# A change to a kernel

A Trainium2 kernel in raw Bass. Each change is traced through the code before it is run; then its result is given, and at the end why.

## The inputs

From the reference program:

~~~python
kernel_name = 'mk_gnn_preln_d4_gnn_r8_22ed6f'
~~~

The reference program's inputs, by name, type and shape:

~~~text
x: float32 [6250, 64]
src: int32 [200000]
dst: int32 [200000]
edge_attr_16: float32 [200000, 16]
edge_attr_8: float32 [200000, 8]
edge_weight: float32 [200000]
L0_gnn_W: float32 [3, 64, 64]
L0_gnn_b: float32 [3, 64]
L1_gnn_W1: float32 [64, 80]
L1_gnn_W2: float32 [64, 64]
L1_gnn_att_l: float32 [64]
L1_gnn_att_r: float32 [64]
L1_gnn_bias: float32 [64]
L1_gnn_ln_gamma: float32 [64]
L1_gnn_ln_beta: float32 [64]
L2_gnn_W1: float32 [136, 64]
L2_gnn_b1: float32 [64]
L2_gnn_W2: float32 [64, 64]
L2_gnn_b2: float32 [64]
L3_gnn_W: float32 [64, 64]
L3_gnn_attn_l: float32 [64]
L3_gnn_attn_r: float32 [64]
L3_gnn_bias: float32 [64]
~~~

## The kernel

This version passes the check below. Parts that the changes do not touch are left out, as marked.

~~~python
import math
from contextlib import ExitStack
import numpy as np
import concourse.bass as bass
from concourse import mybir
F32 = mybir.dt.float32
I32 = mybir.dt.int32
ALU = mybir.AluOpType
ACT = mybir.ActivationFunctionType
AX = mybir.AxisListType
P = 128
N_NODES = 6250
N_EDGES = 200000
D = 64
LAYERS = 3
D16, D8 = 16, 8
T = -(-N_NODES // P)
TP = -(-T // 4) * 4
NB = T + 1
KC = -(-N_EDGES // (P * 32)) * 32
SLAB = 16
GE = 2 * P
NG = -(-((N_EDGES + T * (GE - 1)) // GE) // 8) * 8
PACK = 40
NS = 1680
SCHED = 7
PAY = 32
NO_DST = 8192
W_AT, SRC_AT, DST_AT, E16_AT, E8_AT = 0, 1, 2, 3, 19
ROW = D + 1
ITER = NG // 8
PASSES = 6
MMS = LAYERS + 4
BIG = 2.0 ** 100
MAX_NORM = 1.0 - 0.004
ATANH_MAX = math.atanh(MAX_NORM)
LN_EPS = 1e-5
assert NS % PACK == 0 and (NS // PACK) % 2 == 0 and KC % (2 * SLAB) == 0
assert NS * P >= NG * GE + P * KC - N_EDGES + GE and P * SCHED >= NG + 8
C_ID, C_TRI, C_IOTA, C_ONE, C_BIN, C_GRP = 0, P, 2 * P, 3 * P, 4 * P, 4 * P + NB
C_ALL = C_GRP + SCHED
B_GCN, B_BIAS, B_GAMMA, B_BETA, B_B1, B_B2, B_BIAS3 = 0, 3, 4, 5, 6, 7, 8
N_ROWS = 9
def need(eng, sem, value):
    if isinstance(value, int) and value <= 0:
        return
    eng.wait_ge(sem, value)
class Own:
    def __init__(self, eng, sem):
        self.eng, self.sem, self.n = eng, sem, 0
    def wait(self):
        need(self.eng, self.sem, self.n)
    def count(self, instruction):
        instruction.then_inc(self.sem, 1)
        self.n = self.n + 1
    def then(self, instruction):
        self.count(instruction)
def build(nc, d, out):
    with ExitStack() as ctx:
        def sb(name, shape, dt=F32):
            return ctx.enter_context(nc.sbuf_tensor(name, shape, dt))
        def sem(name):
            return ctx.enter_context(nc.semaphore(name))
        X = sb("X", [P, TP, D])
        U = sb("U", [P, TP, D])
        Y = sb("Y", [P, TP, ROW])
        Z = sb("Z", [P, TP, D])
        ACC = sb("ACC", [P, TP, ROW])
        small = {n: sb("n_" + n, [P, TP]) for n in
                 ("arg", "res", "r", "q", "a", "b", "c", "e", "er", "negmax")}
        W = sb("W", [P, NS])
        DL = sb("DL", [P, NS])
        SRC = sb("SRC", [P, NS], I32)
        EAV = sb("EAV", [P, NS])
        EA8 = sb("EA8", [P, NS, D8])
# ... lines 76 to 91 left out
        before = sb("before", [P, SCHED, T])
        sched_f = sb("sched_f", [P, SCHED])
        sched_i = sb("sched_i", [P, SCHED], I32)
        sched = sb("sched", [1, P * SCHED + 8], I32)
        const = sb("const", [P, C_ALL])
        ident, tri = const[:, C_ID:C_ID + P], const[:, C_TRI:C_TRI + P]
        iota, ones = const[:, C_IOTA:C_IOTA + P], const[:, C_ONE:C_ONE + P]
        bins, groups = const[:, C_BIN:C_BIN + NB], const[:, C_GRP:C_GRP + SCHED]
        big_ident = sb("big_ident", [P, P])
        neg_big = sb("neg_big", [1, P])
        rows = sb("rows", [P, N_ROWS, D])
        W0T = sb("W0T", [D, LAYERS, D])
        W1_1 = sb("W1_1", [D, D + D16])
# ... lines 105 to 107 left out
        WE = sb("WE", [2 * D8, 2, D])
# ... lines 109 to 113 left out
        HB = sb("HB", [P, LAYERS, D])
# ... lines 115 to 117 left out
        ut = sb("ut", [D, 4 * P])
        idx = sb("idx", [P, 2, 8], I32)
        G = sb("G", [P, 16, ROW])
        OH = sb("OH", [P, 4, 2, P])
        EL = sb("EL", [P, 4, 2])
        E8S = sb("E8S", [P, 4, 2 * D8])
        small_ring = {n: sb("r_" + n, [P, 4]) for n in ("negm", "dm", "corr", "gm", "a1", "a2", "b1", "b2")}
        UX = sb("UX", [P, 2, GE])
        PX = sb("PX", [P, 2, GE])
        ZR = sb("ZR", [P, 2, 2, ROW])
        E8T = sb("E8T", [2 * D8, 2, P])
        bank = [ctx.enter_context(nc.psum_tensor(f"bank{i}", [P, 512], F32)) for i in range(8)]
        ps_x = [bank[0], bank[1]]
        ps_e = [bank[2], bank[3]]
        ps_a = [bank[4], bank[5]]
        ps_t = [bank[6], bank[7]]
        packed = nc.dram_tensor("packed", (P, NS, PAY), F32).ap()
        packed_rows = packed.rearrange("p s c -> (p s) c")
        table = nc.dram_tensor("table", (P * TP, ROW), F32).ap()
        sched_d = nc.dram_tensor("sched_d", (P * SCHED,), I32).ap()
        s_const, s_w, s_x, s_dst = sem("s_const"), sem("s_w"), sem("s_x"), sem("s_dst")
        fill_made, filled = sem("fill_made"), sem("filled")
        dve_done = sem("dve_done")
        counted, prefixes = sem("counted"), sem("prefixes")
        sched_made, sched_stored, sched_loaded = sem("sched_made"), sem("sched_stored"), sem("sched_loaded")
# ... lines 143 to 147 left out
        w_small, w_folded = sem("w_small"), sem("w_folded")
# ... lines 149 to 155 left out
        oh_ready, el_ready, x_ready = sem("oh_ready"), sem("el_ready"), sem("x_ready")
        b_done, shift_ready, w_done, p_ready = sem("b_done"), sem("shift_ready"), sem("w_done"), sem("p_ready")
        pe_ready, zr_ready, agg_ready, acc_done = sem("pe_ready"), sem("zr_ready"), sem("agg_ready"), sem("acc_done")
        t_ready, oht_ready, pre_ready, r_ready = sem("t_ready"), sem("oht_ready"), sem("pre_ready"), sem("r_ready")
        out_made, out_stored = sem("out_made"), sem("out_stored")
        GCN, ATT, MLP = "gcn", "att", "mlp"
        PLAN = [(GCN, 0), (GCN, NG), (GCN, 2 * NG), (ATT, 0), (MLP, 0), (ATT, NG)]
        SLOPES = {3: 0.01, 5: 0.2}
        def steps(eng, body, lag):
            for u in range(8):
                body(u, 0)
            with eng.Fori(1, ITER) as i:
                body(None, i)
            for u in range(lag):
                body(u, ITER)
        block = ctx.enter_context(nc.Block())
        @block.sync
        def _(sp):
# ... lines 174 to 192 left out
            sp.wait_ge(sched_made, 2)
            sp.dma_start(sched_d.rearrange("(p j) -> p j", p=P), sched_i[:, :]).then_inc(sched_stored, 16)
            sp.wait_ge(sched_stored, 16)
            sp.dma_start(sched[0:1, 4:4 + P * SCHED], sched_d.rearrange("(a n) -> a n", a=1)).then_inc(sched_loaded, 16)
            sp.wait_ge(pos_made, 1)
            for h in range(2):
                sp.dma_start(slab[:, h, :, :], d["payload"][:, h * SLAB:(h + 1) * SLAB, :]).then_inc(slab_in[h], 16)
                sp.dma_start(slab_pos[:, h, :], pos[:, h * SLAB:(h + 1) * SLAB]).then_inc(slab_in[h], 16)
            with sp.Fori(1, KC // (2 * SLAB)) as i:
                for h in range(2):
                    sp.wait_ge(scattered[h], i * (16 * SLAB))
                    at = i * (2 * SLAB) + h * SLAB
                    sp.dma_start(slab[:, h, :, :], d["payload"][:, bass.ds(at, SLAB), :]).then_inc(slab_in[h], 16)
                    sp.dma_start(slab_pos[:, h, :], pos[:, bass.ds(at, SLAB)]).then_inc(slab_in[h], 16)
            for h in range(2):
                sp.wait_ge(scattered[h], KC // (2 * SLAB) * 16 * SLAB)
# ... lines 209 to 262 left out
        def _(v):
# ... lines 264 to 266 left out
            def ask(instruction):
                instruction.then_inc(fn_arg, 1)
                asked[0] += 1
                v.wait_ge(fn_res, asked[0])
            def nodes(tile):
                return tile[:, :]
            def wide(tile):
                return tile[:, :].unsqueeze(2).to_broadcast([P, TP, D])
            def row_of(r):
                return rows[:, r, :].unsqueeze(1).to_broadcast([P, TP, D])
            A, R = small["arg"], small["res"]
            def reduce64(to, what):
                own.wait()
                own.count(v.tensor_reduce(to, what, AX.X, ALU.add))
            def tt(to, a, b, op):
                own.wait()
                own.count(v.tensor_tensor(to, a, b, op))
            def ts(to, a, s1, s2, op0, op1=ALU.bypass):
                own.wait()
                own.count(v.tensor_scalar(to, a, s1, s2, op0, op1))
            def stt(to, a, s, b, op0, op1):
                own.wait()
                own.count(v.scalar_tensor_tensor(to, a, s, b, op0, op1))
            def recip(to, a):
                own.wait()
                own.count(v.reciprocal(to, a))
            def move(to, a):
                return v.tensor_scalar(to, a, 1.0, None, ALU.mult)
            own.count(v.memset(y_flat[:, 0:PACK * PAY], 0.0))
            own.wait()
            v.memset(fill[:, :, DST_AT:DST_AT + 1].bitcast(I32), NO_DST).then_inc(fill_made, 1)
            v.memset(WE[:, :, :], 0.0).then_inc(fill_made, 1)
            own.count(v.memset(X[:, T:TP, :], 0.0))
            own.count(v.memset(sched[:, :], 0))
            own.count(v.memset(neg_big[:, :], -BIG))
            own.count(v.memset(rank, -1.0))
            v.wait_ge(s_const, 16)
            own.count(v.tensor_scalar(big_ident[:, :], ident, BIG, None, ALU.mult))
            v.wait_ge(s_dst, 16)
            own.count(v.tensor_scalar(pos_hi, dst_raw, 7, None, ALU.logical_shift_right))
            own.wait()
# ... lines 308 to 400 left out
            def norm_to(to, what):
                tt(Z[:, :, :], what, what, ALU.mult)
                reduce64(nodes(A), Z[:, :, :])
                own.wait()
                ask(v.tensor_scalar(nodes(A), nodes(A), 1e-30, None, ALU.max))
                own.count(v.tensor_copy(to, nodes(R)))
# ... lines 407 to 416 left out
            def layer_input():
                standardize(U[:, :, :], X[:, :, :])
                ts(U[:, :, :], U[:, :, :], 0.0, None, ALU.max)
            def node_product(src_step, widths):
                own.wait()
                src_step().then_inc(mm_src, 1)
                m = mm_asked[0]
                mm_asked[0] += 1
                n = widths[-1][1]
                got = ps_t[1][:, 0:4 * n].rearrange("p (t c) -> p t c", t=4)
                def part(i):
                    v.wait_ge(y_ready, i + (13 * m + 1))
                    for a, b, to in widths[:-1]:
                        own.count(move(to[:, bass.ds(i * 4, 4), :], got[:, :, a:b]))
                    a, b, to = widths[-1]
                    move(to[:, bass.ds(i * 4, 4), :], got[:, :, a:b]).then_inc(y_copied, 1)
                k, at = len(widths) - 1, own.n
                with v.Fori(0, TP // 4) as i:
                    part(i)
                own.n = at + k * (TP // 4)
                own.wait()
                v.wait_ge(y_copied, 13 * (m + 1))
            def nop_u():
                return v.tensor_copy(small["c"][:, 0:1], small["r"][:, 0:1])
            def clear_sums():
                own.wait()
                own.count(v.memset(ACC[:, :, :], 0.0))
                own.count(v.memset(nodes(small["negmax"]), 2.0 ** 90))
                own.wait()
            def tiles_of(i, tregs):
                v.load(tregs, sched[0:1, bass.ds(i * 8, 12)] if not isinstance(i, int) else sched[0:1, i * 8:i * 8 + 12])
                return [v.snap(r, min_val=0, max_val=T - 1) for r in tregs]
            def run_pass(n, tregs):
                kind, kb = PLAN[n]
                gb = n * NG
                att = kind == ATT
                slope = SLOPES.get(n)
                sr = small_ring
                def one_hot(g, q, r):
                    need(v, agg_ready, g + (gb - 3))
                    if kind == GCN:
                        for c in range(2):
                            at = bass.ds(g * 2 + c, 1)
                            o = v.tensor_scalar(OH[:, r, c, :], iota, DL[:, at], W[:, at], ALU.is_equal, ALU.mult)
                        o.then_inc(oh_ready, 1)
                        return
                    at = bass.ds(g * 2, 2)
                    v.tensor_tensor(OH[:, r, :, :], iota.unsqueeze(1).to_broadcast([P, 2, P]),
                                    DL[:, at].unsqueeze(2).to_broadcast([P, 2, P]), ALU.is_equal).then_inc(oh_ready, 1)
                    if kind == MLP:
                        move(E8S[:, r, :], EA8[:, at, :].rearrange("p s c -> p (s c)")).then_inc(el_ready, 1)
                        return
                    need_rows(g, q)
                    el = G[:, 2 * q:2 * q + 2, D]
                    if n == 3:
                        v.tensor_tensor(EL[:, r, :], el, EAV[:, at], ALU.add).then_inc(el_ready, 1)
                    else:
                        v.tensor_copy(EL[:, r, :], el).then_inc(el_ready, 1)
                def need_rows(g, q):
                    v.wait_ge(gathered[q], (g - q) * 4 + (32 * (n * ITER + 1)))
                def shift(g, r, t, m0):
                    at = bass.ds(t, 1)
                    v.wait_ge(x_ready, g + (kb + 1))
                    v.tensor_reduce(sr["gm"][:, r:r + 1], ps_x[r % 2][:, 0:GE], AX.X, ALU.max).then_inc(b_done, 1)
                    v.wait_ge(b_done, m0 + 1)
                    v.tensor_scalar(sr["a1"][:, r:r + 1], small["er"][:, at], sr["gm"][:, r:r + 1], -1.0,
                                    ALU.add, ALU.mult).then_inc(b_done, 1)
                    v.wait_ge(b_done, m0 + 2)
                    v.scalar_tensor_tensor(sr["a2"][:, r:r + 1], sr["a1"][:, r:r + 1], slope, sr["a1"][:, r:r + 1],
                                           ALU.mult, ALU.min).then_inc(b_done, 1)
                    v.wait_ge(b_done, m0 + 3)
                    v.tensor_tensor(sr["negm"][:, r:r + 1], small["negmax"][:, at], sr["a2"][:, r:r + 1],
                                    ALU.min).then_inc(b_done, 1)
                    v.wait_ge(b_done, m0 + 4)
                    v.tensor_tensor(sr["dm"][:, r:r + 1], sr["negm"][:, r:r + 1], small["negmax"][:, at],
                                    ALU.subtract).then_inc(b_done, 1)
                    v.tensor_tensor(sr["b1"][:, r:r + 1], sr["negm"][:, r:r + 1], small["er"][:, at],
                                    ALU.add).then_inc(b_done, 1)
                    v.scalar_tensor_tensor(sr["b2"][:, r:r + 1], small["er"][:, at], slope, sr["negm"][:, r:r + 1],
                                           ALU.mult, ALU.add).then_inc(b_done, 1)
                    v.wait_ge(b_done, m0 + 7)
                    move(small["negmax"][:, at], sr["negm"][:, r:r + 1]).then_inc(shift_ready, 1)
                def weigh(g, q, r):
                    v.wait_ge(pe_ready, g + (kb + 1))
                    need(v, agg_ready, g + (gb - 1))
                    p = ZR[:, r % 2, :, D]
                    v.tensor_reduce(p, ps_e[r % 2][:, 0:4].rearrange("p (k c) -> p c k", k=2), AX.X, ALU.max).then_inc(w_done, 1)
                    v.wait_ge(w_done, g + (kb + 1))
                    v.tensor_tensor(ZR[:, r % 2, :, 0:D], G[:, 2 * q:2 * q + 2, 0:D],
                                    p.unsqueeze(2).to_broadcast([P, 2, D]), ALU.mult).then_inc(zr_ready, 1)
                def add_up(g, r, t):
                    v.wait_ge(agg_ready, g + (gb + 1))
                    need(v, acc_done, g + gb)
                    acc = ACC[:, bass.ds(t, 1), :].rearrange("p a c -> p (a c)")
                    if not att:
                        w = D if kind == GCN else ROW
                        v.tensor_tensor(acc[:, 0:w], acc[:, 0:w], ps_a[r % 2][:, 0:w], ALU.add).then_inc(acc_done, 1)
                        return
                    v.wait_ge(p_ready, g + (kb + 1))
                    v.scalar_tensor_tensor(acc, acc, sr["corr"][:, r:r + 1], ps_a[r % 2][:, 0:ROW],
                                           ALU.mult, ALU.add).then_inc(acc_done, 1)
                lag = {GCN: 1, ATT: 3, MLP: 3}[kind]
                def step(u, i, t):
                    def live(back):
                        return not isinstance(i, int) or 0 <= 8 * i + u - back < NG
                    g = i * 8 + u
                    if live(0):
                        one_hot(g, u, u % 4)
                    if att and live(1):
                        m0 = (i * 8 + u) * 7 + (kb - 1) * 7
                        need(v, shift_ready, g + (kb - 1))
                        shift(g - 1, (u - 1) % 4, t[u - 1 + 4], m0)
                    if att and live(2):
                        weigh(g - 2, (u - 2) % 8, (u - 2) % 4)
                    if live(lag):
                        add_up(g - lag, (u - lag) % 4, t[u - lag + 4])
                def body(u, i):
                    if u is None:
                        t = tiles_of(i, tregs)
                        for u in range(8):
                            step(u, i, t)
                    else:
                        if u == 0:
                            body.t = tiles_of(i, tregs)
                        step(u, i, body.t)
                clear_sums()
                steps(v, body, lag)
                v.wait_ge(acc_done, gb + NG)
            v.wait_ge(sched_loaded, 16)
            v.wait_ge(s_x, 16)
            tregs = [v.alloc_register(f"tile{j}") for j in range(12)]
            layer_input()
            q_, r_, a_, b_, c_, e_ = (nodes(small[k]) for k in ("q", "r", "a", "b", "c", "e"))
            norm_to(r_, U[:, :, :])
# ... lines 551 to 655 left out
        def _(a):
            served = [0]
            A, R = small["arg"], small["res"]
            def serve(func, to, arg, scale=1.0):
                served[0] += 1
                a.wait_ge(fn_arg, served[0])
                a.activation(to, arg, func, scale=scale).then_inc(fn_res, 1)
            def nodes_fn(func):
                serve(func, R[:, :], A[:, :])
            def node_product(m):
                def part(i):
                    need(a, tr_ready, i + 13 * m)
                    src = U[:, bass.ds(i * 4, 4), :] if not isinstance(i, int) else U[:, i * 4:i * 4 + 4, :]
                    a.activation(st[:, :, :], src, ACT.Copy).then_inc(st_ready, 1)
                    a.wait_ge(tr_ready, i + (13 * m + 1))
                    need(a, y_ready, i + 13 * m)
                    a.activation(ut[:, :], ps_t[0][0:D, :], ACT.Copy).then_inc(ut_ready, 1)
                a.wait_ge(mm_src, m + 1)
                part(0)
                with a.Fori(1, TP // 4) as i:
                    part(i)
            def att_pass(n):
                kb = PLAN[n][1]
                sr = small_ring
                def scores(g, r):
                    a.wait_ge(x_ready, g + (kb + 1))
                    a.wait_ge(shift_ready, g + (kb + 1))
                    need(a, pe_ready, g + (kb - 1))
                    need(a, acc_done, g + (n * NG - 3))
                    x = ps_x[r % 2][:, 0:GE]
                    a.activation(PX[:, r % 2, :], x, ACT.Exp, bias=sr["b1"][:, r:r + 1])
                    a.activation(UX[:, r % 2, :], x, ACT.Exp, bias=sr["b2"][:, r:r + 1], scale=SLOPES[n])
                    a.activation(sr["corr"][:, r:r + 1], sr["dm"][:, r:r + 1], ACT.Exp).then_inc(p_ready, 1)
                def body(u, i):
                    for u in range(8) if u is None else [u]:
                        if not isinstance(i, int) or 0 <= 8 * i + u - 1 < NG:
                            scores(i * 8 + (u - 1), (u - 1) % 4)
                steps(a, body, 1)
            def mlp_pass(n):
                kb = PLAN[n][1]
                def transposed(g, r):
                    a.wait_ge(t_ready, g + (kb + 1))
                    need(a, pre_ready, g + (kb - 1))
                    a.activation(UX[:, r % 2, :], ps_x[r % 2][:, 0:GE], ACT.Copy)
                    a.activation(E8T[:, r % 2, :], ps_t[r % 2][0:2 * D8, 0:P], ACT.Copy).then_inc(oht_ready, 1)
                def relu(g, r):
                    a.wait_ge(pre_ready, g + (kb + 1))
                    need(a, agg_ready, g + (n * NG - 1))
                    a.activation(ZR[:, r % 2, :, 0:D], ps_e[r % 2][:, 0:2 * D].rearrange("p (s c) -> p s c", s=2),
                                 ACT.Relu).then_inc(r_ready, 1)
                def body(u, i):
                    for u in range(8) if u is None else [u]:
                        if not isinstance(i, int) or 0 <= 8 * i + u - 1 < NG:
                            transposed(i * 8 + (u - 1), (u - 1) % 4)
                        if not isinstance(i, int) or 0 <= 8 * i + u - 2 < NG:
                            relu(i * 8 + (u - 2), (u - 2) % 4)
                steps(a, body, 2)
            serve(ACT.Sqrt, hb_small["r"][:, :], hb_small["arg"][:, :])
            serve(ACT.Tanh, hb_small["t"][:, :], hb_small["norm"][:, :])
            nodes_fn(ACT.Sqrt)
# ... lines 716 to 737 left out
        def _(pe):
# ... lines 739 to 744 left out
            pe.matmul(ps_x[1][:, 8:8 + D16], att_l[:, :].to_broadcast([D, P]), W1_1[:, D:D + D16], start=True, stop=True)
            pe.matmul(ps_x[1][0:D, 32:34], W3T[:, :], att3[:, :], start=True, stop=True).then_inc(w_small, 1)
            def node_product(m, weight, n):
                def part(i):
                    pe.wait_ge(st_ready, i + (13 * m + 1))
                    need(pe, ut_ready, i + 13 * m)
                    for k in range(4):
                        o = pe.matmul(ps_t[0][0:D, k * P:(k + 1) * P], st[:, k, :], ident, start=True, stop=True)
                    o.then_inc(tr_ready, 1)
                    pe.wait_ge(ut_ready, i + (13 * m + 1))
                    need(pe, y_copied, i + 13 * m)
                    for k in range(4):
                        o = pe.matmul(ps_t[1][:, k * n:(k + 1) * n], ut[:, k * P:(k + 1) * P], weight,
                                      start=True, stop=True)
                    o.then_inc(y_ready, 1)
                part(0)
                with pe.Fori(1, TP // 4) as i:
                    part(i)
            def sums(g, r, n, parts, w):
                need(pe, acc_done, g + (n * NG - 1))
                for c in range(2):
                    o = pe.matmul(ps_a[r % 2][:, 0:w], OH[:, r, c, :], parts[c], start=c == 0, stop=c == 1)
                o.then_inc(agg_ready, 1)
            def need_rows(g, q, n):
                pe.wait_ge(gathered[q], (g - q) * 4 + (32 * (n * ITER + 1)))
            def gcn_pass(n):
                def body(u, i):
                    for u in range(8) if u is None else [u]:
                        g = i * 8 + u
                        pe.wait_ge(oh_ready, g + (n * NG + 1))
                        need_rows(g, u, n)
                        sums(g, u % 4, n, [G[:, 2 * u + c, 0:D] for c in range(2)], D)
                steps(pe, body, 0)
            def att_pass(n):
                kb = PLAN[n][1]
                eb = {3: 0, 5: 2 * NG}[n]
                def matrix(g, r):
                    pe.wait_ge(oh_ready, g + (n * NG + 1))
                    pe.wait_ge(el_ready, g + (eb + 1))
                    need(pe, p_ready, g + (kb - 1))
                    for c in range(2):
                        x = ps_x[r % 2][:, c * P:(c + 1) * P]
                        pe.matmul(x, OH[:, r, c, :], big_ident[:, :], start=True, stop=False)
                        pe.matmul(x, ones[0:1, :], neg_big[:, :], start=False, stop=False)
                        o = pe.matmul(x, EL[:, r, c:c + 1].to_broadcast([P, P]), ident, start=False, stop=True)
                    o.then_inc(x_ready, 1)
                def probs(g, r):
                    pe.wait_ge(p_ready, g + (kb + 1))
                    need(pe, zr_ready, g + (kb - 1))
                    for k, e in enumerate((PX, UX)):
                        for c in range(2):
                            o = pe.matmul(ps_e[r % 2][:, 2 * k + c:2 * k + c + 1], e[:, r % 2, c * P:(c + 1) * P],
                                          ones[:, 0:1], start=True, stop=True)
                    o.then_inc(pe_ready, 1)
                def step(u, i):
                    def live(back):
                        return not isinstance(i, int) or 0 <= 8 * i + u - back < NG
                    g = i * 8 + u
                    if live(0):
                        matrix(g, u % 4)
                    if live(1):
                        probs(g - 1, (u - 1) % 4)
                    if live(2):
                        r = (u - 2) % 4
                        pe.wait_ge(zr_ready, g + (kb - 1))
                        sums(g - 2, r, n, [ZR[:, r % 2, c, :] for c in range(2)], ROW)
                def body(u, i):
                    for u in range(8) if u is None else [u]:
                        step(u, i)
                steps(pe, body, 2)
            def mlp_pass(n, tregs):
                kb = PLAN[n][1]
                eb = NG
                def transposes(g, r):
                    pe.wait_ge(oh_ready, g + (n * NG + 1))
                    pe.wait_ge(el_ready, g + (eb + 1))
                    need(pe, oht_ready, g + (kb - 1))
                    for c in range(2):
                        pe.transpose(ps_x[r % 2][:, c * P:(c + 1) * P], OH[:, r, c, :], ident)
                    pe.transpose(ps_t[r % 2][0:2 * D8, 0:P], E8S[:, r, :], ident).then_inc(t_ready, 1)
                def hidden(g, q, r, t):
                    pe.wait_ge(oht_ready, g + (kb + 1))
                    need_rows(g, q, n)
                    need(pe, r_ready, g + (kb - 1))
                    for c in range(2):
                        e = ps_e[r % 2][:, c * D:(c + 1) * D]
                        pe.matmul(e, UX[:, r % 2, c * P:(c + 1) * P],
                                  Z[:, bass.ds(t, 1), :].rearrange("p a c -> p (a c)"), start=True, stop=False)
                        pe.matmul(e, E8T[:, r % 2, :], WE[:, c, :], start=False, stop=False)
                        o = pe.matmul(e, ident, G[:, 2 * q + c, 0:D], start=False, stop=True)
                    o.then_inc(pre_ready, 1)
                def step(u, i, t):
                    def live(back):
                        return not isinstance(i, int) or 0 <= 8 * i + u - back < NG
                    g = i * 8 + u
                    if live(0):
                        transposes(g, u % 4)
                    if live(1):
                        hidden(g - 1, (u - 1) % 8, (u - 1) % 4, t[u + 3])
                    if live(2):
                        r = (u - 2) % 4
                        pe.wait_ge(r_ready, g + (kb - 1))
                        sums(g - 2, r, n, [ZR[:, r % 2, c, :] for c in range(2)], ROW)
                def tiles_of(i):
                    pe.load(tregs, sched[0:1, bass.ds(i * 8, 12)] if not isinstance(i, int) else sched[0:1, i * 8:i * 8 + 12])
                    return [pe.snap(r, min_val=0, max_val=T - 1) for r in tregs]
                def body(u, i):
                    if u is None:
                        t = tiles_of(i)
                        for u in range(8):
                            step(u, i, t)
                    else:
                        if u == 0:
                            body.t = tiles_of(i)
                        step(u, i, body.t)
                steps(pe, body, 2)
            pe.wait_ge(sched_loaded, 16)
            tregs = [pe.alloc_register(f"tile{j}") for j in range(12)]
            for layer in range(LAYERS):
                node_product(layer, W0T[:, layer, :], D)
                gcn_pass(layer)
# ... lines 866 to 872 left out
def constants():
    c = np.zeros((P, C_ALL), np.float32)
    c[:, C_ID:C_ID + P] = np.eye(P)
    c[:, C_TRI:C_TRI + P] = np.triu(np.ones((P, P)), 1)
    c[:, C_IOTA:C_IOTA + P] = np.arange(P)
    c[:, C_ONE:C_ONE + P] = 1.0
    c[:, C_BIN:C_BIN + NB] = np.arange(NB)
    c[:, C_GRP:C_GRP + SCHED] = np.arange(P * SCHED).reshape(P, SCHED)
    return c
def kernel(x, src, dst, edge_attr_16, edge_attr_8, edge_weight, L0_gnn_W, L0_gnn_b, L1_gnn_W1, L1_gnn_W2,
# ... lines 883 to 914 left out
    d = {k: nc.dram_tensor("in_" + k, v.shape, mybir.dt.from_np(v.dtype), kind="ExternalInput").ap() for k, v in arrays.items()}
    out = nc.dram_tensor("out", (N_NODES, D), F32, kind="ExternalOutput").ap()
# ... lines 917 to 920 left out
~~~

## The check

Each version is built for the chip and then run in the instruction-level simulator with its race detector on. The run must end, and the outputs must be finite and agree with the reference within bounds. A version can fail by a data race, a semaphore race, a deadlock, NaN or inf, wrong values, a read of memory that it has not written, or a refusal by the build. The simulator fills memory that was never written with NaN and refuses most reads of bytes that still belong to an earlier tile.

## Change 1, to the kernel above

~~~diff
--- before.py
+++ after.py
@@ -5,6 +5,7 @@
 from concourse import mybir
 F32 = mybir.dt.float32
 I32 = mybir.dt.int32
+BF16 = mybir.dt.bfloat16
 ALU = mybir.AluOpType
 ACT = mybir.ActivationFunctionType
 AX = mybir.AxisListType
@@ -97,8 +98,10 @@
         ident, tri = const[:, C_ID:C_ID + P], const[:, C_TRI:C_TRI + P]
         iota, ones = const[:, C_IOTA:C_IOTA + P], const[:, C_ONE:C_ONE + P]
         bins, groups = const[:, C_BIN:C_BIN + NB], const[:, C_GRP:C_GRP + SCHED]
-        big_ident = sb("big_ident", [P, P])
-        neg_big = sb("neg_big", [1, P])
+        big_ident = sb("big_ident", [P, P], BF16)
+        neg_big = sb("neg_big", [1, GE], BF16)
+        ones_b = sb("ones_b", [1, P], BF16)
+        iota_b = sb("iota_b", [P, P], BF16)
         rows = sb("rows", [P, N_ROWS, D])
         W0T = sb("W0T", [D, LAYERS, D])
         W1_1 = sb("W1_1", [D, D + D16])
@@ -118,19 +121,20 @@
         ut = sb("ut", [D, 4 * P])
         idx = sb("idx", [P, 2, 8], I32)
         G = sb("G", [P, 16, ROW])
-        OH = sb("OH", [P, 4, 2, P])
+        OH = sb("OH", [P, 8, 2, P])
+        OHB = sb("OHB", [P, 4, 2, P], BF16)
         EL = sb("EL", [P, 4, 2])
         E8S = sb("E8S", [P, 4, 2 * D8])
         small_ring = {n: sb("r_" + n, [P, 4]) for n in ("negm", "dm", "corr", "gm", "a1", "a2", "b1", "b2")}
-        UX = sb("UX", [P, 2, GE])
-        PX = sb("PX", [P, 2, GE])
-        ZR = sb("ZR", [P, 2, 2, ROW])
-        E8T = sb("E8T", [2 * D8, 2, P])
+        UX = sb("UX", [P, 4, GE])
+        PX = sb("PX", [P, 4, GE])
+        ZR = sb("ZR", [P, 4, 2, ROW])
+        E8T = sb("E8T", [2 * D8, 4, P])
         bank = [ctx.enter_context(nc.psum_tensor(f"bank{i}", [P, 512], F32)) for i in range(8)]
-        ps_x = [bank[0], bank[1]]
-        ps_e = [bank[2], bank[3]]
-        ps_a = [bank[4], bank[5]]
-        ps_t = [bank[6], bank[7]]
+        ps_x = [bank[k] for k in (0, 1, 2, 7)]
+        ps_e = [bank[3], bank[4]]
+        ps_a = [bank[5], bank[6]]
+        ps_t = [bank[5], bank[6]]
         packed = nc.dram_tensor("packed", (P, NS, PAY), F32).ap()
         packed_rows = packed.rearrange("p s c -> (p s) c")
         table = nc.dram_tensor("table", (P * TP, ROW), F32).ap()
@@ -193,7 +197,7 @@
             sp.wait_ge(sched_made, 2)
             sp.dma_start(sched_d.rearrange("(p j) -> p j", p=P), sched_i[:, :]).then_inc(sched_stored, 16)
             sp.wait_ge(sched_stored, 16)
-            sp.dma_start(sched[0:1, 4:4 + P * SCHED], sched_d.rearrange("(a n) -> a n", a=1)).then_inc(sched_loaded, 16)
+            sp.dma_start(sched[0:1, 8:8 + P * SCHED], sched_d.rearrange("(a n) -> a n", a=1)).then_inc(sched_loaded, 16)
             sp.wait_ge(pos_made, 1)
             for h in range(2):
                 sp.dma_start(slab[:, h, :, :], d["payload"][:, h * SLAB:(h + 1) * SLAB, :]).then_inc(slab_in[h], 16)
@@ -299,8 +303,10 @@
             own.count(v.memset(X[:, T:TP, :], 0.0))
             own.count(v.memset(sched[:, :], 0))
             own.count(v.memset(neg_big[:, :], -BIG))
+            own.count(v.memset(ones_b[:, :], 1.0))
             own.count(v.memset(rank, -1.0))
             v.wait_ge(s_const, 16)
+            own.count(v.tensor_copy(iota_b[:, :], iota))
             own.count(v.tensor_scalar(big_ident[:, :], ident, BIG, None, ALU.mult))
             v.wait_ge(s_dst, 16)
             own.count(v.tensor_scalar(pos_hi, dst_raw, 7, None, ALU.logical_shift_right))
@@ -444,7 +450,7 @@
                 own.count(v.memset(nodes(small["negmax"]), 2.0 ** 90))
                 own.wait()
             def tiles_of(i, tregs):
-                v.load(tregs, sched[0:1, bass.ds(i * 8, 12)] if not isinstance(i, int) else sched[0:1, i * 8:i * 8 + 12])
+                v.load(tregs, sched[0:1, bass.ds(i * 8, 16)] if not isinstance(i, int) else sched[0:1, i * 8:i * 8 + 16])
                 return [v.snap(r, min_val=0, max_val=T - 1) for r in tregs]
             def run_pass(n, tregs):
                 kind, kb = PLAN[n]
@@ -453,40 +459,48 @@
                 slope = SLOPES.get(n)
                 sr = small_ring
                 def one_hot(g, q, r):
-                    need(v, agg_ready, g + (gb - 3))
-                    if kind == GCN:
-                        for c in range(2):
-                            at = bass.ds(g * 2 + c, 1)
-                            o = v.tensor_scalar(OH[:, r, c, :], iota, DL[:, at], W[:, at], ALU.is_equal, ALU.mult)
-                        o.then_inc(oh_ready, 1)
-                        return
-                    at = bass.ds(g * 2, 2)
-                    v.tensor_tensor(OH[:, r, :, :], iota.unsqueeze(1).to_broadcast([P, 2, P]),
-                                    DL[:, at].unsqueeze(2).to_broadcast([P, 2, P]), ALU.is_equal).then_inc(oh_ready, 1)
-                    if kind == MLP:
-                        move(E8S[:, r, :], EA8[:, at, :].rearrange("p s c -> p (s c)")).then_inc(el_ready, 1)
-                        return
+                    need(v, agg_ready, g + (gb - 7))
+                    for c in range(2):
+                        at = bass.ds(g * 2 + c, 1)
+                        if kind == GCN:
+                            o = v.tensor_scalar(OH[:, q, c, :], iota, DL[:, at], W[:, at], ALU.is_equal, ALU.mult)
+                        else:
+                            o = v.tensor_scalar(OH[:, q, c, :], iota, DL[:, at], None, ALU.is_equal)
+                    o.then_inc(oh_ready, 1)
+                def mask_and_score(g, q, r):
+                    need(v, x_ready, g + (kb - 3))
+                    for c in range(2):
+                        v.tensor_scalar(OHB[:, r, c, :], iota_b[:, :], DL[:, bass.ds(g * 2 + c, 1)], None, ALU.is_equal)
                     need_rows(g, q)
                     el = G[:, 2 * q:2 * q + 2, D]
                     if n == 3:
-                        v.tensor_tensor(EL[:, r, :], el, EAV[:, at], ALU.add).then_inc(el_ready, 1)
+                        v.tensor_tensor(EL[:, r, :], el, EAV[:, bass.ds(g * 2, 2)], ALU.add).then_inc(el_ready, 1)
                     else:
                         v.tensor_copy(EL[:, r, :], el).then_inc(el_ready, 1)
+                def attributes(g, r):
+                    need(v, t_ready, g + (kb - 3))
+                    move(E8S[:, r, :], EA8[:, bass.ds(g * 2, 2), :].rearrange("p s c -> p (s c)")).then_inc(el_ready, 1)
                 def need_rows(g, q):
                     v.wait_ge(gathered[q], (g - q) * 4 + (32 * (n * ITER + 1)))
                 def shift(g, r, t, m0):
                     at = bass.ds(t, 1)
+                    need(v, p_ready, g + (kb - 3))
                     v.wait_ge(x_ready, g + (kb + 1))
-                    v.tensor_reduce(sr["gm"][:, r:r + 1], ps_x[r % 2][:, 0:GE], AX.X, ALU.max).then_inc(b_done, 1)
+                    v.tensor_reduce(sr["gm"][:, r:r + 1], ps_x[r][:, 0:GE], AX.X, ALU.max).then_inc(b_done, 1)
+                    yield
                     v.wait_ge(b_done, m0 + 1)
+                    need(v, shift_ready, g + kb)
                     v.tensor_scalar(sr["a1"][:, r:r + 1], small["er"][:, at], sr["gm"][:, r:r + 1], -1.0,
                                     ALU.add, ALU.mult).then_inc(b_done, 1)
+                    yield
                     v.wait_ge(b_done, m0 + 2)
                     v.scalar_tensor_tensor(sr["a2"][:, r:r + 1], sr["a1"][:, r:r + 1], slope, sr["a1"][:, r:r + 1],
                                            ALU.mult, ALU.min).then_inc(b_done, 1)
+                    yield
                     v.wait_ge(b_done, m0 + 3)
                     v.tensor_tensor(sr["negm"][:, r:r + 1], small["negmax"][:, at], sr["a2"][:, r:r + 1],
                                     ALU.min).then_inc(b_done, 1)
+                    yield
                     v.wait_ge(b_done, m0 + 4)
                     v.tensor_tensor(sr["dm"][:, r:r + 1], sr["negm"][:, r:r + 1], small["negmax"][:, at],
                                     ALU.subtract).then_inc(b_done, 1)
@@ -494,16 +508,19 @@
                                     ALU.add).then_inc(b_done, 1)
                     v.scalar_tensor_tensor(sr["b2"][:, r:r + 1], small["er"][:, at], slope, sr["negm"][:, r:r + 1],
                                            ALU.mult, ALU.add).then_inc(b_done, 1)
-                    v.wait_ge(b_done, m0 + 7)
+                    v.wait_ge(b_done, m0 + 5)
                     move(small["negmax"][:, at], sr["negm"][:, r:r + 1]).then_inc(shift_ready, 1)
+                    yield
                 def weigh(g, q, r):
                     v.wait_ge(pe_ready, g + (kb + 1))
-                    need(v, agg_ready, g + (gb - 1))
-                    p = ZR[:, r % 2, :, D]
+                    need(v, agg_ready, g + (gb - 3))
+                    p = ZR[:, r, :, D]
                     v.tensor_reduce(p, ps_e[r % 2][:, 0:4].rearrange("p (k c) -> p c k", k=2), AX.X, ALU.max).then_inc(w_done, 1)
+                    yield
                     v.wait_ge(w_done, g + (kb + 1))
-                    v.tensor_tensor(ZR[:, r % 2, :, 0:D], G[:, 2 * q:2 * q + 2, 0:D],
+                    v.tensor_tensor(ZR[:, r, :, 0:D], G[:, 2 * q:2 * q + 2, 0:D],
                                     p.unsqueeze(2).to_broadcast([P, 2, D]), ALU.mult).then_inc(zr_ready, 1)
+                    yield
                 def add_up(g, r, t):
                     v.wait_ge(agg_ready, g + (gb + 1))
                     need(v, acc_done, g + gb)
@@ -515,21 +532,35 @@
                     v.wait_ge(p_ready, g + (kb + 1))
                     v.scalar_tensor_tensor(acc, acc, sr["corr"][:, r:r + 1], ps_a[r % 2][:, 0:ROW],
                                            ALU.mult, ALU.add).then_inc(acc_done, 1)
-                lag = {GCN: 1, ATT: 3, MLP: 3}[kind]
+                lag = {GCN: 1, ATT: 6, MLP: 6}[kind]
                 def step(u, i, t):
                     def live(back):
                         return not isinstance(i, int) or 0 <= 8 * i + u - back < NG
                     g = i * 8 + u
+                    if att:
+                        m0 = (i * 8 + u) * 7 + (kb - 2) * 7
+                        s2 = shift(g - 2, (u - 2) % 4, t[u - 2 + 8], m0) if live(2) else iter(())
+                        s4 = weigh(g - 4, (u - 4) % 8, (u - 4) % 4) if live(4) else iter(())
+                        next(s2, None)
+                        if live(0):
+                            one_hot(g, u, u % 4)
+                        next(s2, None)
+                        next(s4, None)
+                        next(s2, None)
+                        if live(lag):
+                            add_up(g - lag, (u - lag) % 4, t[u - lag + 8])
+                        next(s2, None)
+                        next(s4, None)
+                        next(s2, None)
+                        if live(0):
+                            mask_and_score(g, u, u % 4)
+                        return
                     if live(0):
                         one_hot(g, u, u % 4)
-                    if att and live(1):
-                        m0 = (i * 8 + u) * 7 + (kb - 1) * 7
-                        need(v, shift_ready, g + (kb - 1))
-                        shift(g - 1, (u - 1) % 4, t[u - 1 + 4], m0)
-                    if att and live(2):
-                        weigh(g - 2, (u - 2) % 8, (u - 2) % 4)
+                        if kind == MLP:
+                            attributes(g, u % 4)
                     if live(lag):
-                        add_up(g - lag, (u - lag) % 4, t[u - lag + 4])
+                        add_up(g - lag, (u - lag) % 4, t[u - lag + 8])
                 def body(u, i):
                     if u is None:
                         t = tiles_of(i, tregs)
@@ -544,7 +575,7 @@
                 v.wait_ge(acc_done, gb + NG)
             v.wait_ge(sched_loaded, 16)
             v.wait_ge(s_x, 16)
-            tregs = [v.alloc_register(f"tile{j}") for j in range(12)]
+            tregs = [v.alloc_register(f"tile{j}") for j in range(16)]
             layer_input()
             q_, r_, a_, b_, c_, e_ = (nodes(small[k]) for k in ("q", "r", "a", "b", "c", "e"))
             norm_to(r_, U[:, :, :])
@@ -680,36 +711,35 @@
                 def scores(g, r):
                     a.wait_ge(x_ready, g + (kb + 1))
                     a.wait_ge(shift_ready, g + (kb + 1))
-                    need(a, pe_ready, g + (kb - 1))
+                    need(a, pe_ready, g + (kb - 3))
                     need(a, acc_done, g + (n * NG - 3))
-                    x = ps_x[r % 2][:, 0:GE]
-                    a.activation(PX[:, r % 2, :], x, ACT.Exp, bias=sr["b1"][:, r:r + 1])
-                    a.activation(UX[:, r % 2, :], x, ACT.Exp, bias=sr["b2"][:, r:r + 1], scale=SLOPES[n])
+                    a.activation(PX[:, r, :], ps_x[r][:, 0:GE], ACT.Exp, bias=sr["b1"][:, r:r + 1])
+                    a.activation(UX[:, r, :], ps_x[r][:, 0:GE], ACT.Exp, bias=sr["b2"][:, r:r + 1], scale=SLOPES[n])
                     a.activation(sr["corr"][:, r:r + 1], sr["dm"][:, r:r + 1], ACT.Exp).then_inc(p_ready, 1)
                 def body(u, i):
                     for u in range(8) if u is None else [u]:
-                        if not isinstance(i, int) or 0 <= 8 * i + u - 1 < NG:
-                            scores(i * 8 + (u - 1), (u - 1) % 4)
-                steps(a, body, 1)
+                        if not isinstance(i, int) or 0 <= 8 * i + u - 2 < NG:
+                            scores(i * 8 + (u - 2), (u - 2) % 4)
+                steps(a, body, 2)
             def mlp_pass(n):
                 kb = PLAN[n][1]
                 def transposed(g, r):
                     a.wait_ge(t_ready, g + (kb + 1))
-                    need(a, pre_ready, g + (kb - 1))
-                    a.activation(UX[:, r % 2, :], ps_x[r % 2][:, 0:GE], ACT.Copy)
-                    a.activation(E8T[:, r % 2, :], ps_t[r % 2][0:2 * D8, 0:P], ACT.Copy).then_inc(oht_ready, 1)
+                    need(a, pre_ready, g + (kb - 3))
+                    a.activation(UX[:, r, :], ps_x[r][:, 0:GE], ACT.Copy)
+                    a.activation(E8T[:, r, :], ps_x[r][0:2 * D8, GE:GE + P], ACT.Copy).then_inc(oht_ready, 1)
                 def relu(g, r):
                     a.wait_ge(pre_ready, g + (kb + 1))
-                    need(a, agg_ready, g + (n * NG - 1))
-                    a.activation(ZR[:, r % 2, :, 0:D], ps_e[r % 2][:, 0:2 * D].rearrange("p (s c) -> p s c", s=2),
+                    need(a, agg_ready, g + (n * NG - 3))
+                    a.activation(ZR[:, r, :, 0:D], ps_e[r % 2][:, 0:2 * D].rearrange("p (s c) -> p s c", s=2),
                                  ACT.Relu).then_inc(r_ready, 1)
                 def body(u, i):
                     for u in range(8) if u is None else [u]:
-                        if not isinstance(i, int) or 0 <= 8 * i + u - 1 < NG:
-                            transposed(i * 8 + (u - 1), (u - 1) % 4)
                         if not isinstance(i, int) or 0 <= 8 * i + u - 2 < NG:
-                            relu(i * 8 + (u - 2), (u - 2) % 4)
-                steps(a, body, 2)
+                            transposed(i * 8 + (u - 2), (u - 2) % 4)
+                        if not isinstance(i, int) or 0 <= 8 * i + u - 4 < NG:
+                            relu(i * 8 + (u - 4), (u - 4) % 4)
+                steps(a, body, 4)
             serve(ACT.Sqrt, hb_small["r"][:, :], hb_small["arg"][:, :])
             serve(ACT.Tanh, hb_small["t"][:, :], hb_small["norm"][:, :])
             nodes_fn(ACT.Sqrt)
@@ -760,10 +790,10 @@
                 part(0)
                 with pe.Fori(1, TP // 4) as i:
                     part(i)
-            def sums(g, r, n, parts, w):
+            def sums(g, q, r, n, parts, w):
                 need(pe, acc_done, g + (n * NG - 1))
                 for c in range(2):
-                    o = pe.matmul(ps_a[r % 2][:, 0:w], OH[:, r, c, :], parts[c], start=c == 0, stop=c == 1)
+                    o = pe.matmul(ps_a[r % 2][:, 0:w], OH[:, q, c, :], parts[c], start=c == 0, stop=c == 1)
                 o.then_inc(agg_ready, 1)
             def need_rows(g, q, n):
                 pe.wait_ge(gathered[q], (g - q) * 4 + (32 * (n * ITER + 1)))
@@ -773,80 +803,81 @@
                         g = i * 8 + u
                         pe.wait_ge(oh_ready, g + (n * NG + 1))
                         need_rows(g, u, n)
-                        sums(g, u % 4, n, [G[:, 2 * u + c, 0:D] for c in range(2)], D)
+                        sums(g, u, u % 4, n, [G[:, 2 * u + c, 0:D] for c in range(2)], D)
                 steps(pe, body, 0)
             def att_pass(n):
                 kb = PLAN[n][1]
                 eb = {3: 0, 5: 2 * NG}[n]
                 def matrix(g, r):
-                    pe.wait_ge(oh_ready, g + (n * NG + 1))
                     pe.wait_ge(el_ready, g + (eb + 1))
-                    need(pe, p_ready, g + (kb - 1))
+                    need(pe, p_ready, g + (kb - 3))
+                    x = ps_x[r][:, 0:GE]
+                    pe.matmul(x, ones_b[:, :], neg_big[:, :], start=True, stop=False)
                     for c in range(2):
-                        x = ps_x[r % 2][:, c * P:(c + 1) * P]
-                        pe.matmul(x, OH[:, r, c, :], big_ident[:, :], start=True, stop=False)
-                        pe.matmul(x, ones[0:1, :], neg_big[:, :], start=False, stop=False)
-                        o = pe.matmul(x, EL[:, r, c:c + 1].to_broadcast([P, P]), ident, start=False, stop=True)
+                        pe.matmul(x[:, c * P:(c + 1) * P], OHB[:, r, c, :], big_ident[:, :], start=False, stop=False)
+                    for c in range(2):
+                        o = pe.matmul(x[:, c * P:(c + 1) * P], EL[:, r, c:c + 1].to_broadcast([P, P]), ident,
+                                      start=False, stop=c == 1)
                     o.then_inc(x_ready, 1)
                 def probs(g, r):
                     pe.wait_ge(p_ready, g + (kb + 1))
-                    need(pe, zr_ready, g + (kb - 1))
+                    need(pe, w_done, g + (kb - 1))
                     for k, e in enumerate((PX, UX)):
                         for c in range(2):
-                            o = pe.matmul(ps_e[r % 2][:, 2 * k + c:2 * k + c + 1], e[:, r % 2, c * P:(c + 1) * P],
+                            o = pe.matmul(ps_e[r % 2][:, 2 * k + c:2 * k + c + 1], e[:, r, c * P:(c + 1) * P],
                                           ones[:, 0:1], start=True, stop=True)
                     o.then_inc(pe_ready, 1)
                 def step(u, i):
                     def live(back):
                         return not isinstance(i, int) or 0 <= 8 * i + u - back < NG
                     g = i * 8 + u
-                    if live(0):
-                        matrix(g, u % 4)
                     if live(1):
-                        probs(g - 1, (u - 1) % 4)
-                    if live(2):
-                        r = (u - 2) % 4
-                        pe.wait_ge(zr_ready, g + (kb - 1))
-                        sums(g - 2, r, n, [ZR[:, r % 2, c, :] for c in range(2)], ROW)
+                        matrix(g - 1, (u - 1) % 4)
+                    if live(3):
+                        probs(g - 3, (u - 3) % 4)
+                    if live(5):
+                        r = (u - 5) % 4
+                        pe.wait_ge(zr_ready, g + (kb - 4))
+                        sums(g - 5, (u - 5) % 8, r, n, [ZR[:, r, c, :] for c in range(2)], ROW)
                 def body(u, i):
                     for u in range(8) if u is None else [u]:
                         step(u, i)
-                steps(pe, body, 2)
+                steps(pe, body, 5)
             def mlp_pass(n, tregs):
                 kb = PLAN[n][1]
                 eb = NG
-                def transposes(g, r):
+                def transposes(g, q, r):
                     pe.wait_ge(oh_ready, g + (n * NG + 1))
                     pe.wait_ge(el_ready, g + (eb + 1))
-                    need(pe, oht_ready, g + (kb - 1))
+                    need(pe, oht_ready, g + (kb - 3))
                     for c in range(2):
-                        pe.transpose(ps_x[r % 2][:, c * P:(c + 1) * P], OH[:, r, c, :], ident)
-                    pe.transpose(ps_t[r % 2][0:2 * D8, 0:P], E8S[:, r, :], ident).then_inc(t_ready, 1)
+                        pe.transpose(ps_x[r][:, c * P:(c + 1) * P], OH[:, q, c, :], ident)
+                    pe.transpose(ps_x[r][0:2 * D8, GE:GE + P], E8S[:, r, :], ident).then_inc(t_ready, 1)
                 def hidden(g, q, r, t):
                     pe.wait_ge(oht_ready, g + (kb + 1))
                     need_rows(g, q, n)
                     need(pe, r_ready, g + (kb - 1))
                     for c in range(2):
                         e = ps_e[r % 2][:, c * D:(c + 1) * D]
-                        pe.matmul(e, UX[:, r % 2, c * P:(c + 1) * P],
+                        pe.matmul(e, UX[:, r, c * P:(c + 1) * P],
                                   Z[:, bass.ds(t, 1), :].rearrange("p a c -> p (a c)"), start=True, stop=False)
-                        pe.matmul(e, E8T[:, r % 2, :], WE[:, c, :], start=False, stop=False)
+                        pe.matmul(e, E8T[:, r, :], WE[:, c, :], start=False, stop=False)
                         o = pe.matmul(e, ident, G[:, 2 * q + c, 0:D], start=False, stop=True)
                     o.then_inc(pre_ready, 1)
                 def step(u, i, t):
                     def live(back):
                         return not isinstance(i, int) or 0 <= 8 * i + u - back < NG
                     g = i * 8 + u
-                    if live(0):
-                        transposes(g, u % 4)
                     if live(1):
-                        hidden(g - 1, (u - 1) % 8, (u - 1) % 4, t[u + 3])
-                    if live(2):
-                        r = (u - 2) % 4
-                        pe.wait_ge(r_ready, g + (kb - 1))
-                        sums(g - 2, r, n, [ZR[:, r % 2, c, :] for c in range(2)], ROW)
+                        transposes(g - 1, (u - 1) % 8, (u - 1) % 4)
+                    if live(3):
+                        hidden(g - 3, (u - 3) % 8, (u - 3) % 4, t[u - 3 + 8])
+                    if live(5):
+                        r = (u - 5) % 4
+                        pe.wait_ge(r_ready, g + (kb - 4))
+                        sums(g - 5, (u - 5) % 8, r, n, [ZR[:, r, c, :] for c in range(2)], ROW)
                 def tiles_of(i):
-                    pe.load(tregs, sched[0:1, bass.ds(i * 8, 12)] if not isinstance(i, int) else sched[0:1, i * 8:i * 8 + 12])
+                    pe.load(tregs, sched[0:1, bass.ds(i * 8, 16)] if not isinstance(i, int) else sched[0:1, i * 8:i * 8 + 16])
                     return [pe.snap(r, min_val=0, max_val=T - 1) for r in tregs]
                 def body(u, i):
                     if u is None:
@@ -857,9 +888,9 @@
                         if u == 0:
                             body.t = tiles_of(i)
                         step(u, i, body.t)
-                steps(pe, body, 2)
+                steps(pe, body, 5)
             pe.wait_ge(sched_loaded, 16)
-            tregs = [pe.alloc_register(f"tile{j}") for j in range(12)]
+            tregs = [pe.alloc_register(f"tile{j}") for j in range(16)]
             for layer in range(LAYERS):
                 node_product(layer, W0T[:, layer, :], D)
                 gcn_pass(layer)
~~~

### Trace

**Step 1. The diff in order.**
- `BF16`. `big_ident` becomes bf16, `neg_big` becomes bf16 [1, GE], and `ones_b` and `iota_b` are new.
- `OH` goes to 8 slots. `OHB` is new, bf16, with 4 slots. `UX`, `PX`, `ZR` and `E8T` go from 2 slots to 4.
- Banks: `ps_x` takes 0, 1, 2, 7; `ps_e` takes 3, 4; `ps_a` and `ps_t` both take 5, 6.
- `sched` is loaded at offset 8, with 16 registers per load.
- Vector: `one_hot` is split into `one_hot`, `mask_and_score` and `attributes`. `shift` and `weigh` become generators, interleaved in `step`. The lag is 6 for ATT and MLP.
- Scalar: ring distances go from 2 to 4, and lags are 2 and 4.
- Tensor: `matrix` runs its mask products on bf16, its `oh_ready` wait goes, and `probs` waits on `w_done`. Lags are 5.

**Step 2. Schedule indices.** T = 49, NG = 832, ITER = 104, P*SCHED = 896. The DMA fills 8..903 of a 904-wide tensor. Register j of trip i holds group 8i+j-8, so `t[u - 2 + 8]` is group g-2 and `t[u - lag + 8]` is g-6. In MLP, `t[u - 3 + 8]` is g-3. The last load, i = 104, reads 832..847, which is inside. It reaches group 839, as the old offset 4 with 12 registers did. Entries 0..7 come from `memset(sched[:, :], 0)`.

**Step 3. New constants.** `ones_b` and `neg_big` are memset on Vector. `iota_b` and `big_ident` are written after `s_const`. All are counted in `own`, and `own.wait()` follows before any pass. Powers of two and 0..127 are exact in bf16. Tensor reads them only after `el_ready`, which comes later on Vector. Both operands of each new matmul are bf16, and the output is fp32.

**Step 4. Does the mask still sum correctly?** The first matmul covers columns 0:256 of the bank with `start=True`, giving -2^100 everywhere and setting the bits. The two `OHB` products add 2^100 where matched, giving exact 0, and then `EL` is added. No later `start=True` falls in that bank before the reads, so nothing clears the bits. Columns 0:128 get no `stop=True` of their own. The Trainium skill's PSUM page says `last_mm` has no effect on the chip and that synchronised reads mid-group are allowed, so the values are right.

**Step 5. Is dropping `oh_ready` in `matrix` safe?** It now reads `OHB` and `EL`. `OHB` halves are written before the `EL` instruction that increments `el_ready`. Vector is strict FIFO, and an op starts after the previous pipe empties, so the increment follows both halves. `sums` reads `OH[q]` after `zr_ready`; `one_hot` of that group was issued four steps before that `weigh`. Both closed.

**Step 6. Attention rings.** With group number G:
- `one_hot` waits `agg_ready` at G+gb-7, which is `sums(G-8)`, for 8 slots.
- `OHB` and `EL` wait `x_ready` at G+kb-3, which is `matrix(G-4)`.
- `ps_x` is rewritten after `p_ready` at G+kb-3, so `scores(G-4)` is done, and that followed Vector's `gm` through `shift_ready`.
- `PX` and `UX` wait for `probs(G-4)`, and `ZR` waits for `sums(G-4)`.
- `negm`, `dm`, `b1` and `b2` wait for `scores(G-4)`. `corr` waits for `add_up(G-4)`.
- `probs` waits `w_done` at G+kb-1, so the reduce of G-2, the only Vector reader of `ps_e`, is done. `ps_a` waits for `add_up(G-2)`.

Every distance equals its ring length.

**Step 7. The generators.** `shift` has five pieces (gm; a1; a2; negm; dm, b1, b2, move), and `step` makes five `next(s2, None)` calls. `weigh` has two and gets two. Therefore nothing is left unissued. `m0` is 7(g-2+kb); the seven `b_done` increments keep their order. The move waits m0+5, which is `dm`, the last reader of the old `negmax`. `b1` and `b2` do not read `negmax`, and `negm` was complete at m0+4. Could `scores` see `b2` unfinished now that m0+7 is gone? The move carrying `shift_ready` follows `b2` on the same FIFO engine. The next group's `negm` read is covered by `need(v, shift_ready, g + kb)`, placed before a1.

**Step 8. Deadlock in attention.** Vector step g needs `matrix(g-2)`, `probs(g-4)` and `sums(g-6)`, all Tensor step g-1. That step needs `el_ready(g-2)`, `scores(g-4)`, the reduce of g-6, `ZR(g-6)` and `add_up(g-8)`. Each comes from Vector step g-2 or earlier; `scores(g-4)` follows `shift(g-4)` of step g-2. At g = 0 every need is nonpositive or its item is not live. At g = 400 the distances stand. The tail: Vector u = 0..5 ends with `add_up(831)`; Tensor u = 0..4 ends with `sums(831)`; Scalar u = 0..1 ends with `scores(831)`. No cycle.

**Step 9. MLP.** `attributes(g)` waits `transposes(g-4)`. `transposes(G)` waits for Scalar's `transposed(G-4)`. `UX` and `E8T` wait for `hidden(G-4)`. `ZR` waits for `sums(G-4)`, and `ps_e` for `relu(G-2)`. Tensor step g's `hidden(g-3)` and `sums(g-5)` need Scalar step g-1, which needs Tensor step g-2. Scalar's tail u = 0..3 ends with `relu(831)`. The attribute transpose uses columns 256:384, up to byte 1536 of the 2048-byte bank. Its two neighbours in the bank are whole transposes, so cleared bits lose no data.

**Step 10. The shared banks 5 and 6.** A node product writes `ps_t[0]` only after `st_ready`, which follows `mm_src`, issued by Vector after `acc_done` reached gb+NG; every `ps_a` read is finished. In the other direction, a pass's first `sums` follows Vector increments issued after `v.wait_ge(y_copied, 13 * (m + 1))`. Scalar's read of `ps_t[0]` precedes `ut_ready`, then `y_ready`, then `y_copied`. Bank use in the omitted setup is unseen.

**Step 11. Pass boundaries.** ATT 5 has kb = NG, so its `p_ready` wait is stale against MLP's use of `ps_x` and `UX`. The chain is `transposed` to `hidden` to `relu` to `sums` to `add_up`, then `acc_done` at gb+NG before the next `one_hot` and `el_ready`. This orders both. GCN uses `OH[q]` with q = u on both sides.

**Step 12. Space and omitted places.** Growth is 12,560 bytes per partition; the visible buffers come to about 192,000 bytes against about 212,800. Omitted tensors prevent a total. Who sets column D of `ZR` before MLP is omitted, as are the gather's reuse wait for `G` and setup's banks.

**Step 13. Weighing.** No printed line yields a fault. The riskiest new access is `ps_t` sharing banks with `ps_a`, closed inside passes by `v.wait_ge(y_copied, 13 * (m + 1))` and `v.wait_ge(acc_done, gb + NG)`. What remains is setup's use of those banks, the `ZR` column, the gather's reuse wait for `G` and the space total. The forecast is a pass.

Verdict before the run: it passes the check (chance of passing: 75 in 100).

### Result

The version passed the check.

## Why change 1 passed

A near version failed with a data race:

~~~text
PsumBankConflict: PSUM bank conflict (core 0): DVE READ(bank0) and the earlier PE WRITE(bank0) both use PSUM bank 0, partitions 0-31, and nothing orders them: the earlier instruction is PE instruction #5 and engine DVE is only synchronized with PE instructions through #2.
Prior Instruction I-7332 :  PE Matmult out=[dt.float32@bank0_set+288:[[512, 64], [1, 2]]] in=[dt.float32@att3_set:[[2, 64], [1, 2]], dt.float32@W3T_set:[[64, 64], [1, 64]]] start_tensor_calc=True stop_tensor_calc=True tile_size=(64, 64) tile_position=(0, 0)  update:S[w_small]++1
[cut]
~~~

From that version to this one (the hunks that bear on the fault; 9 others are left out):

~~~diff
--- before.py
+++ after.py
@@ -132,9 +132,8 @@
         E8T = sb("E8T", [2 * D8, 4, P])
         bank = [ctx.enter_context(nc.psum_tensor(f"bank{i}", [P, 512], F32)) for i in range(8)]
-        ps_x = [bank[r // 2][:, r % 2 * GE:r % 2 * GE + GE] for r in range(4)]
-        ps_e = [bank[2 + r // 2][:, r % 2 * P:r % 2 * P + P] for r in range(4)]
-        ps_a = [bank[4 + r // 2][:, r % 2 * P:r % 2 * P + ROW] for r in range(4)]
-        ps_8 = [bank[6 + r // 2][0:2 * D8, r % 2 * P:r % 2 * P + P] for r in range(4)]
-        ps_t = [bank[6], bank[7]]
+        ps_x = [bank[k] for k in (0, 1, 2, 7)]
+        ps_e = [bank[3], bank[4]]
+        ps_a = [bank[5], bank[6]]
+        ps_t = [bank[5], bank[6]]
         packed = nc.dram_tensor("packed", (P, NS, PAY), F32).ap()
         packed_rows = packed.rearrange("p s c -> (p s) c")
~~~

The weakest point was which PSUM tensors share a bank. The rule is on the PSUM page of the Trainium skill: two engines must not touch one bank and quadrant at once, even at disjoint columns. The message applies the same rule.

In the near version, `ps_x = [bank[r // 2][:, r % 2 * GE:r % 2 * GE + GE] for r in range(4)]` put `ps_x[0]` and `ps_x[1]` both in bank 0. The setup product `pe.matmul(ps_x[1][0:D, 32:34], W3T[:, :], att3[:, :], ...)` therefore wrote from column 256 + 32 = 288, exactly the `bank0_set+288` of I-7332. Vector then read bank 0 while ordered only behind Tensor #2, not #5. The message does not name that read; likely it is a setup read of `ps_x[0]`, in left-out lines.

`ps_x = [bank[k] for k in (0, 1, 2, 7)]` keeps slots 0 and 1 in banks 0 and 1, as in the passing kernel, so setup results in slot 0 and setup results in slot 1 stay in separate banks. The same line protects the pass loops: `matrix` may write one slot while Vector and Scalar read its neighbour.

`ps_e` and `ps_a` keep two whole banks, so their waits reach two groups back: `need(pe, w_done, g + (kb - 1))`, `need(pe, r_ready, g + (kb - 1))` and `need(pe, acc_done, g + (n * NG - 1))`.

On a chip. No chip run of this version is shown, and a pass in the simulator leaves that open.

The trace in hindsight. The forecast was right. Steps 6 to 9 carry it: ring distances and lags recount correctly, as do the 12,560 bytes of step 12.

Step 8 is false where it says that at g = 0 every need is nonpositive or its item is not live: in pass 3 `need(v, agg_ready, g + (gb - 7))` asks for 3 * 832 - 7 = 2489, and in pass 5 `need(v, x_ready, g + (kb - 3))` asks for 829. Earlier passes have already met both counts, so the absence of a deadlock stands.

Step 5 is false where it says "an op starts after the previous pipe empties": the VectorE page of the Trainium skill says an op that is not held starts earlier, and calls the drain no data-visibility fence. The run settles that order for the checker alone.

Step 10 left setup banks "unseen", though two setup products into `ps_x[1]` are printed. Step 13 named the `ps_t` and `ps_a` sharing as riskiest; the near version broke on `ps_x` slots sharing a bank.

The pass settles, in the build and the simulator, the doubts of steps 10 and 12 that rested on left-out lines: the space total in the build, and setup's banks, column D of `ZR` and the reuse of `G` in the simulator.

To carry over. When a ring of PSUM slots is deepened or remapped, list by bank every user of each slot name, one-time setup products included, and check that any two engines on one bank are ordered, since disjoint columns of a bank do not help.
